# A change to a kernel

A Trainium2 kernel in raw Bass. Each change is traced through the code before it is run; then its result is given, and at the end why.

## The inputs

From the reference program:

~~~python
kernel_name = 'mk_gnn_preln_d4_gnn_r32_1f10a5'
~~~

The reference program's inputs, by name, type and shape:

~~~text
x: float32 [3125, 32]
src: int32 [53125]
dst: int32 [53125]
edge_attr_16: float32 [53125, 16]
edge_type_20: int32 [53125]
L0_gnn_V1: float32 [8, 32, 32]
L0_gnn_a1: float32 [20, 8]
L0_gnn_loop1: float32 [32, 32]
L0_gnn_b1: float32 [32]
L0_gnn_V2: float32 [8, 32, 32]
L0_gnn_a2: float32 [20, 8]
L0_gnn_loop2: float32 [32, 32]
L0_gnn_b2: float32 [32]
L2_gnn_W1f: float32 [80, 64]
L2_gnn_b1f: float32 [64]
L2_gnn_W2f: float32 [64, 32]
L2_gnn_b2f: float32 [32]
L2_gnn_W1b: float32 [80, 64]
L2_gnn_b1b: float32 [64]
L2_gnn_W2b: float32 [64, 32]
L2_gnn_b2b: float32 [32]
L2_gnn_W1n: float32 [64, 64]
L2_gnn_b1n: float32 [64]
L2_gnn_W2n: float32 [64, 32]
L2_gnn_b2n: float32 [32]
L3_gnn_Wq: float32 [32, 32]
L3_gnn_Wk: float32 [32, 32]
L3_gnn_Wv: float32 [32, 32]
L3_gnn_Wo: float32 [32, 32]
~~~

## The kernel

This version passes the check below. Parts that the changes do not touch are left out, as marked.

~~~python
from contextlib import ExitStack
import concourse.bass as bass
from concourse import mybir
ALU = mybir.AluOpType
ACT = mybir.ActivationFunctionType
F32 = mybir.dt.float32
BF16 = mybir.dt.bfloat16
F16 = mybir.dt.float16
I32 = mybir.dt.int32
U32 = mybir.dt.uint32
AX_X = mybir.AxisListType.X
P = 128
N = 3125
E = 53125
R = 20
NBASIS = 8
F = 32
FE = 16
HID = 64
HEADS, DH = 4, 8
LN_EPS = 1e-5
NB = (N + P - 1) // P
NP_ = NB * P
LAST = N - (NB - 1) * P
# ... lines 25 to 32 stand in the diff
assert EC % (SG * SB) == 0
QJ = (NB // 4) * P + LAST
NEG = -1.0e30
OW = F + HEADS
BANK = 512
class Steps:
    def __init__(self, eng, sem, base=0):
        self.eng, self.sem, self.base, self.count = eng, sem, base, 0
    def done(self, instruction):
# ... lines 42 to 47 stand in the diff
        return stack.enter_context(nc.sbuf_tensor(name, shape, dt))
    def ps(stack, name, shape, dt=F32):
        return stack.enter_context(nc.psum_tensor(name, shape, dt))
    taken = []
    def sem(stack, name):
        taken.append(stack.enter_context(nc.semaphore(name)))
        return taken[-1]
# ... lines 55 to 65 left out
    with ctx:
        d = {
            "sorted": nc.dram_tensor("sorted_edges", (T * P, REC), F32, kind="Internal").ap(),
            "messages": nc.dram_tensor("message_table", (NP_ * R, F), F32, kind="Internal").ap(),
            "nodes": nc.dram_tensor("node_table", (NP_, F), F32, kind="Internal").ap(),
            "kv": nc.dram_tensor("kv_table", (NP_, 2 * F), F32, kind="Internal").ap(),
# ... lines 72 to 99 left out
def sort_edges(nc, a, s, d, sb, ps, sem):
    with ExitStack() as st:
        stage = sb(st, "stage", [EP, EC, REC])
# ... lines 103 to 107 left out
        with ExitStack() as st2:
# ... lines 109 to 137 left out
            with nc.Block() as block:
# ... lines 139 to 175 left out
                def _(dve):
# ... lines 177 to 202 left out
                    dve.tensor_tensor(off[:], off[:], run[:, 0:NB], ALU.subtract).then_inc(cols, 1)
# ... lines 204 to 237 left out
        with ExitStack() as st2:
            sbuf = [sb(st2, f"scatter_rows{g}", [EP, SG, REC]) for g in range(SB)]
            ibuf = [sb(st2, f"scatter_index{g}", [EP, SG], U32) for g in range(SB)]
# ... lines 241 to 245 left out
            with nc.Block() as block:
# ... lines 247 to 262 left out
                def _(act):
                    def copies(i, first):
                        for g in range(SB):
                            if not first:
                                act.wait_ge(sent[g], i * (16 * SG))
                            act.copy(sbuf[g][:], stage[:, bass.ds((i * SB + g) * SG, SG), :]).then_inc(rows_ready, 1)
# ... lines 269 to 273 left out
                def _(dve):
                    def copies(i, first):
                        for g in range(SB):
                            if not first:
                                dve.wait_ge(sent[g], i * (16 * SG))
                            dve.tensor_copy(ibuf[g][:], row[:, bass.ds((i * SB + g) * SG, SG)]).then_inc(index_ready, 1)
# ... lines 280 to 289 left out
    with ExitStack() as st:
        f = sb(st, "index_scratch", [P, T])
        back = sem(st, "records_back")
        vs = sem(st, "index_steps")
# ... lines 294 to 305 left out
def norm_vector(dve, s, v, ln_var, ln_std):
# ... lines 307 to 314 left out
    dve.tensor_scalar(stat[:, 1, :], stat[:, 0, :], 1.0 / F, LN_EPS, ALU.mult, ALU.add).then_inc(ln_var, 1)
    dve.wait_ge(ln_std, 1)
    v.done(dve.reciprocal(stat[:, 3, :], stat[:, 2, :]))
    v.done(dve.scalar_tensor_tensor(out=h3, in0=c3, scalar=0.0, in1=bc(3), op0=ALU.max, op1=ALU.mult))
# ... lines 319 to 321 left out
def transpose_nodes(pe, s, pt, h_ready, turned, taken):
    pe.wait_ge(h_ready, 1)
    for c in range((NB + 3) // 4):
# ... lines 325 to 329 left out
        last.then_inc(turned, 1)
def copy_transposed(eng, copy, s, pt, turned, taken):
    for c in range((NB + 3) // 4):
        n = min(4 * P, NP_ - 4 * P * c)
        eng.wait_ge(turned, c + 1)
        copy(s["hT"][0:F, 4 * P * c:4 * P * c + n], pt[c % 2][0:F, 0:n]).then_inc(taken, 1)
TURNS = (NB + 3) // 4
def table_stage(nc, a, s, d, sb, ps, sem, st, layer):
# ... lines 338 to 344 left out
    py = [[ps(st, f"p_message{layer}{i}{j}", [P, BANK]) for j in range(2)] for i in range(2)]
    x_in, x_zeroed, w_in, wstep, w_ready = (sem(st, f"{n}{layer}") for n in ("x_in", "x_zeroed", "w_in", "wsteps", "w_ready"))
    h_ready, vs, ln_var, ln_std = (sem(st, f"{n}{layer}") for n in ("h_ready", "vsteps", "ln_var", "ln_std"))
    turned, taken, made = (sem(st, f"{n}{layer}") for n in ("turned", "taken", "messages_made"))
    got = [sem(st, f"message_copied{layer}{j}") for j in range(2)]
    out = [sem(st, f"message_out{layer}{i}") for i in range(2)]
    def sp_part(sp):
        sp.dma_start(V[:], a[f"L0_gnn_V{layer}"].rearrange("b i o -> i b o")).then_inc(w_in, 16)
        sp.dma_start(coef[:], a[f"L0_gnn_a{layer}"].rearrange("(z r) b -> z (r b)", z=1)
                     .to_broadcast([F, R * NBASIS])).then_inc(w_in, 16)
# ... lines 355 to 364 left out
    def pool_part(pool):
# ... lines 366 to 375 left out
        pool.sem_inc(w_ready, 1)
    def dve_part(dve):
# ... lines 378 to 383 left out
        dve.sem_inc(h_ready, 1)
# ... lines 385 to 390 left out
    def act_part(act):
        if layer == 1:
            norm_scalar(act, s, ln_var, ln_std)
        for b in range(NB):
# ... lines 395 to 397 left out
            act.copy(y[b % 2][:, half:2 * half], py[b % 2][1][:, 0:half]).then_inc(got[1], 1)
# ... lines 399 to 406 left out
                    pe.wait_ge(got[j], b - 1)
            for j in range(2):
                last = pe.matmul(py[b % 2][j][:, 0:half], s["hT"][0:F, b * P:(b + 1) * P],
                                 w2[:, j * half:(j + 1) * half], start=True, stop=True)
            last.then_inc(made, 1)
# ... lines 412 to 430 stand in the diff
                                out=rows[b][:, t, :], out_offset=None, in_=table,
                                in_offset=bass.IndirectOffsetOnAxis(ap=ibuf[b][:, t:t + 1], axis=0))\
# ... lines 433 to 441 stand in the diff
                            last = dve.tensor_scalar(hot[b][:, t, :], s["iota"][:],
                                                     s["rec"][:, bass.ds(g * G + t, 1), DSTL], None, ALU.is_equal)
# ... lines 444 to 458 stand in the diff
                                             start=False, stop=True, skip_group_check=True)
                        last.then_inc(used, 1)
            if "sp" in parts:
                @block.sync
                def _(sp):
# ... lines 464 to 468 left out
def relational_layers(nc, a, s, d, sb, ps, sem):
    def layer(k, after):
        with ExitStack() as st0:
# ... lines 472 to 484 left out
            add_up_pass(nc, s, sb, ps, sem, f"rel{k}", d["messages"], s["idx_msg"], init, after)
# ... lines 486 to 502 left out
def residual_norm(nc, s, d, sb, ps, sem, tag, acc):
    with ExitStack() as st:
        vs, ln_var, ln_std, h_ready, h_out = (sem(st, f"{n}_{tag}") for n in
                                              ("res_steps", "ln_var", "ln_std", "h_ready", "h_out"))
        with nc.Block() as block:
            @block.vector
            def _(dve):
# ... lines 510 to 512 left out
                dve.sem_inc(h_ready, 1)
# ... lines 514 to 522 left out
def sum_layer(nc, a, s, d, sb, ps, sem):
    with ExitStack() as st0:
        zeros = sb(st0, "sum_zeros", [1, BANK])
        zeroed = sem(st0, "sum_zeroed")
        def init(st, acc):
            def pe_part(pe):
                pe.wait_ge(zeroed, 1)
# ... lines 530 to 533 left out
        with nc.Block() as block:
            @block.vector
            def _(dve):
                dve.memset(zeros[:], 0.0).then_inc(zeroed, 1)
# ... lines 538 to 541 left out
def flow_layer(nc, a, s, d, sb, ps, sem):
    XW = 2 * F + FE + 1
    with ExitStack() as st:
        W1 = sb(st, "flow_w1", [XW, 2 * HID])
        W2 = sb(st, "flow_w2", [2 * HID, 2 * F])
        b2 = sb(st, "flow_b2", [P, 2 * F])
# ... lines 548 to 555 left out
        w_in, w_zero = sem(st, "flow_weights_in"), sem(st, "flow_w2_zeroed")
        with ExitStack() as st2:
            iotaj = sb(st2, "iota_j", [P, QJ], F16)
            srcj = sb(st2, "source_j", [P, T])
            qm = sb(st2, "source_q_mask", [P, T, 4], BF16)
# ... lines 561 to 588 stand in the diff
                    w1f, w1b = a["L2_gnn_W1f"], a["L2_gnn_W1b"]
                    for rows, frm, bwd in ((0, F, 0), (F, 0, F)):
                        sp.dma_start(W1[rows:rows + F, 0:HID], w1f[frm:frm + F, :]).then_inc(w_in, 16)
                        sp.dma_start(W1[rows:rows + F, HID:2 * HID], w1b[bwd:bwd + F, :]).then_inc(w_in, 16)
                    sp.dma_start(W1[2 * F:2 * F + FE, 0:HID], w1f[2 * F:2 * F + FE, :]).then_inc(w_in, 16)
                    sp.dma_start(W1[2 * F:2 * F + FE, HID:2 * HID], w1b[2 * F:2 * F + FE, :]).then_inc(w_in, 16)
                    sp.dma_start(W1[XW - 1:XW, 0:HID], to_row(a["L2_gnn_b1f"], HID)).then_inc(w_in, 16)
                    sp.dma_start(W1[XW - 1:XW, HID:2 * HID], to_row(a["L2_gnn_b1b"], HID)).then_inc(w_in, 16)
                    sp.dma_start(b2[:, 0:F], to_row(a["L2_gnn_b2f"], F).to_broadcast([P, F])).then_inc(w_in, 16)
                    sp.dma_start(b2[:, F:2 * F], to_row(a["L2_gnn_b2b"], F).to_broadcast([P, F])).then_inc(w_in, 16)
# ... lines 599 to 603 left out
                    sp.dma_start(W2[0:HID, 0:F], a["L2_gnn_W2f"]).then_inc(w_in, 16)
                    sp.dma_start(W2[HID:2 * HID, F:2 * F], a["L2_gnn_W2b"]).then_inc(w_in, 16)
# ... lines 606 to 611 left out
                def _(dve):
                    v = Steps(dve, vs)
                    dve.memset(W2[:], 0.0).then_inc(w_zero, 1)
# ... lines 615 to 623 left out
                    v.done(dve.tensor_scalar(si2[:], si2[:], 3, None, ALU.bitwise_and))
                    v.done(dve.tensor_copy(sf[:], si2[:]))
                    for q in range(4):
                        dve.scalar_tensor_tensor(out=qm[:, :, q], in0=sf[:], scalar=float(q), in1=s["rec"][:, :, ONE],
                                                 op0=ALU.is_equal, op1=ALU.mult)
# ... lines 629 to 669 stand in the diff
                        v.done(dve.tensor_tensor(rest[b][:], mb, parts[b][:, :, 0, :], ALU.subtract))
                        v.done(dve.tensor_copy(parts[b][:, :, 1, :], rest[b][:]))
                        assert v.count == MS
                        dve.tensor_tensor(parts[b][:, :, 2, :], rest[b][:], parts[b][:, :, 1, :], ALU.subtract)\
                            .then_inc(msg_ready, 1)
                        dve.wait_ge(msg_ready, g + 1)
                        for k in range(3):
                            last = dve.tensor_tensor(
                                S[b][:, :, k, :].rearrange("p t (q f) -> p t q f", q=4),
# ... lines 679 to 784 stand in the diff
            px = [ps(st2, f"p_node{i}", [P, BANK]) for i in range(2)]
            po = ps(st2, "p_node_out", [P, 2 * BANK])
            vs, b_ready, b_turned, b_taken, t_turned, t_taken, h_done, h_ready, o_done, ln_var, ln_std, x_ready, h_out = (
                sem(st2, f"node_{n}") for n in ("steps", "back_ready", "back_turned", "back_taken", "turned", "taken",
                                                "hidden_done", "hidden_ready", "out_done", "ln_var", "ln_std",
                                                "x_ready", "h_out"))
            with nc.Block() as block:
                @block.vector
                def _(dve):
                    v = Steps(dve, vs)
                    dve.tensor_copy(back[:], accB[:, 0:QJ]).then_inc(b_ready, 1)
# ... lines 796 to 802 left out
                    for c in range(TURNS):
                        n = min(4, NB - 4 * c) * P
                        dve.wait_ge(t_turned, c + 1)
                        if c >= 2:
                            dve.wait_ge(h_done, c - 1)
                        dve.tensor_copy(FT[c % 2][:, 0:n], px[c % 2][0:2 * F, 0:n]).then_inc(t_taken, 1)
                    dve.wait_ge(o_done, 1)
# ... lines 810 to 813 left out
                def _(act):
                    for c in range(TURNS):
                        n = min(4, NB - 4 * c) * P
                        act.wait_ge(h_done, c + 1)
# ... lines 818 to 824 left out
                def _(pe):
# ... lines 826 to 840 left out
                    for c in range(TURNS):
# ... lines 842 to 847 left out
                        pe.matmul(po[0:HID, (c % 2) * BANK:(c % 2) * BANK + n], Wn1[:], FT[c % 2][:, 0:n],
                                  start=True, stop=True).then_inc(h_done, 1)
# ... lines 850 to 854 left out
                    last.then_inc(o_done, 1)
def attention_layer(nc, a, s, d, out, sb, ps, sem):
    with ExitStack() as st:
        q = sb(st, "att_q", [P, NB * F])
        Wo = sb(st, "att_wo", [F, F])
        tmax = sb(st, "tile_max", [P, T, HEADS])
        O = sb(st, "tile_sums", [P, T, OW])
        w_in = sem(st, "att_weights_in")
        with ExitStack() as st2:
# ... lines 864 to 867 left out
            turned, taken, q_done, q_taken, kv_out, kv_taken, h_ready, w_sent = (
                sem(st2, f"att_{n}") for n in
                ("turned", "taken", "qkv_done", "q_taken", "kv_out", "kv_taken", "h_ready", "w_sent"))
            with nc.Block() as block:
# ... lines 872 to 881 left out
                def _(dve):
                    dve.sem_inc(h_ready, 1)
# ... lines 884 to 894 left out
                def _(pe):
# ... lines 896 to 898 left out
                    for c in range(TURNS):
                        if c >= 2:
                            pe.wait_ge(q_taken, c - 1)
                            pe.wait_ge(kv_taken, c - 1)
                        for b in range(4 * c, min(4 * c + 4, NB)):
                            last = pe.matmul(pp[c % 2][:, 3 * F * (b % 4):3 * F * (b % 4 + 1)],
# ... lines 905 to 924 stand in the diff
            pP = ps(st2, "p_att_parts", [P, 2 * BANK], BF16)
            pR = [ps(st2, f"p_att_scores{t}", [P, BANK]) for t in range(G)]
            pO = ps(st2, "p_att_sums", [P, BANK])
            (indexed, hot_ready, go, ot_done, ot_copied, q_done, vs, parts_ready, parts_turned, parts_copied,
             score_done, max_ready, rows_done, gap_ready, e_ready, msg_ready, o_done, o_copied, pre, max_kept, go_pe) = (
                sem(st2, f"attp_{n}") for n in
# ... lines 931 to 937 stand in the diff
                    pool.memset(pick[:], 0.0).then_inc(pre, 1)
                    pool.wait_ge(pre, 1)
                    n = 1
                    for k in range(3):
                        for t in range(G):
                            v = pick[:, t * HEADS:(t + 1) * HEADS, :]
                            pool.affine_select(out=v, in_=v, compare_op=ALU.not_equal, fill=1.0,
                                               base=-((t * 3 + k) * HEADS), pattern=[[-1, HEADS], [0, P]],
                                               channel_multiplier=1).then_inc(pre, 1)
# ... lines 947 to 960 stand in the diff
                                    out=KV[b][:, t, :], out_offset=None, in_=d["kv"],
                                    in_offset=bass.IndirectOffsetOnAxis(ap=ibuf[b][:, t:t + 1], axis=0))\
# ... lines 963 to 978 stand in the diff
                        v.done(dve.tensor_reduce(sc[b][:].rearrange("p t h -> p (t h)"),
                                                 prod[:].rearrange("p t (h e) -> p (t h) e", e=DH), AX_X, ALU.add))
# ... lines 981 to 1041 stand in the diff
                            c = pe.snap(regs[t], min_val=0, max_val=(NB - 1) * F)
# ... lines 1043 to 1054 stand in the diff
                            pe.matmul(r, s["identb"][:], away[b][:, t, :].unsqueeze(1).to_broadcast([P, HEADS, P]),
                                      start=True, stop=False, skip_group_check=True)
                            for h in range(HEADS):
# ... lines 1058 to 1083 stand in the diff
            dblk = sb(st2, "tile_blocks", [1, T + 1])
            edge = sb(st2, "block_edges", [1, 2 * T])
            m1 = sb(st2, "max_so_far", [P, HEADS, T])
            m2 = sb(st2, "max_of_block", [P, HEADS, T])
            w = sb(st2, "tile_weight", [P, T, HEADS])
# ... lines 1089 to 1095 left out
            vs, e_ready, rep, gap, wexp, weighed, summed, att_ready, turned, taken, o_done, x_ready, x_out = (
                sem(st2, f"join_{n}") for n in ("steps", "edges_ready", "replicated", "gap_ready", "exp_ready",
# ... lines 1098 to 1101 left out
            with nc.Block() as block:
                @block.vector
                def _(dve):
# ... lines 1105 to 1111 left out
                    dve.tensor_copy(edge[:, T:2 * T - 1], edge[:, 1:T]).then_inc(e_ready, 1)
# ... lines 1113 to 1123 left out
                    dve.tensor_tensor(w[:], tmax[:], m2[:].rearrange("p h t -> p t h"), ALU.subtract).then_inc(gap, 1)
                    dve.wait_ge(wexp, 1)
                    for lo in range(0, T, T // 2):
# ... lines 1127 to 1129 left out
                        dve.tensor_tensor(O[:, sl, F:OW], O[:, sl, F:OW], w[:, sl], ALU.mult).then_inc(weighed, 1)
# ... lines 1131 to 1138 left out
                    for c in range(TURNS):
                        n = min(4, NB - 4 * c) * P
                        dve.wait_ge(turned, c + 1)
                        dve.tensor_copy(aT[:, 4 * P * c:4 * P * c + n], pe_[c % 2][0:F, 0:n]).then_inc(taken, 1)
                    dve.wait_ge(o_done, 1)
                    dve.tensor_tensor(s["x"][:], po[:, 0:NB * F], s["x"][:], ALU.add).then_inc(x_ready, 1)
                @block.scalar
                def _(act):
                    act.wait_ge(gap, 1)
                    act.activation(w[:], w[:], ACT.Exp).then_inc(wexp, 1)
                @block.tensor
                def _(pe):
# ... lines 1151 to 1155 left out
                    regs = [pe.alloc_register(f"join_col{t}") for t in range(G)]
# ... lines 1157 to 1168 left out
                    for c in range(TURNS):
# ... lines 1170 to 1174 left out
                        last.then_inc(turned, 1)
# ... lines 1176 to 1179 left out
                    last.then_inc(o_done, 1)
# ... lines 1181 to 1205 left out
~~~

## The check

Each version is built for the chip and then run in the instruction-level simulator with its race detector on. The run must end, and the outputs must be finite and agree with the reference within bounds. A version can fail by a data race, a semaphore race, a deadlock, NaN or inf, wrong values, a read of memory that it has not written, or a refusal by the build. The simulator fills memory that was never written with NaN and refuses most reads of bytes that still belong to an earlier tile.

## Change 1, to the kernel above

~~~diff
--- before.py
+++ after.py
@@ -25,8 +25,10 @@
 EP, EC = 125, 425
 assert EP * EC == E
 G = 4
-T = ((E - NB) // P + NB + 2 * G - 1) // (2 * G) * (2 * G)
+BUFS = 4
+T = ((E - NB) // P + NB + BUFS * G - 1) // (BUFS * G) * (BUFS * G)
 NG = T // G
+ROUNDS = NG // BUFS
 ONE, DSTL, SRC, TYPE, REC = FE, FE + 1, FE + 2, FE + 3, FE + 4
 SG = 5
 SB = 5
@@ -42,6 +44,18 @@
         instruction.then_inc(self.sem, 1)
         self.count += 1
         self.eng.wait_ge(self.sem, self.base + self.count)
+def pipeline(eng, step, lag):
+    for k in range(BUFS):
+        step(0, k)
+    with eng.Fori(1, ROUNDS) as i:
+        for k in range(BUFS):
+            step(i, k)
+    for k in range(lag):
+        step(ROUNDS, k)
+def stage(function, i, k, behind, *more):
+    i, k = i + (k - behind) // BUFS, (k - behind) % BUFS
+    if not isinstance(i, int) or 0 <= i < ROUNDS:
+        function(i, i * BUFS + k, k, *more)
 def build(nc, a, out):
     ctx = ExitStack()
     def sb(stack, name, shape, dt=F32):
@@ -412,19 +426,19 @@
     return {"sp": sp_part, "pool": pool_part, "dve": dve_part, "act": act_part, "pe": pe_part}
 def add_up_pass(nc, s, sb, ps, sem, name, table, index, init, finish):
     with ExitStack() as st:
-        rows = [sb(st, f"{name}_rows{b}", [P, G, F]) for b in range(2)]
-        ibuf = [sb(st, f"{name}_index{b}", [P, G], U32) for b in range(2)]
-        hot = [sb(st, f"{name}_onehot{b}", [P, G, P]) for b in range(2)]
+        rows = [sb(st, f"{name}_rows{b}", [P, G, F]) for b in range(BUFS)]
+        ibuf = [sb(st, f"{name}_index{b}", [P, G], U32) for b in range(BUFS)]
+        hot = [sb(st, f"{name}_onehot{b}", [P, G, P]) for b in range(BUFS)]
         acc = ps(st, f"{name}_acc", [P, 2 * BANK])
-        gathered = [sem(st, f"{name}_gathered{b}") for b in range(2)]
+        gathered = [sem(st, f"{name}_gathered{b}") for b in range(BUFS)]
         indexed, hot_ready, used, go = (sem(st, f"{name}_{n}") for n in ("indexed", "onehot_ready", "used", "waits"))
         parts = init(st, acc)
         with nc.Block() as block:
             @block.gpsimd
             def _(pool):
-                with pool.Fori(0, NG // 2) as it:
-                    for b in range(2):
-                        pool.wait_ge(indexed, it * 2 + b + 1)
+                with pool.Fori(0, ROUNDS) as i:
+                    for b in range(BUFS):
+                        pool.wait_ge(indexed, i * BUFS + b + 1)
                         pool.sem_inc(go, 1)
                         for t in range(G):
                             pool.indirect_dma_start(
@@ -433,9 +447,9 @@
                                 .then_inc(gathered[b], 16)
             @block.vector
             def _(dve):
-                with dve.Fori(0, NG // 2) as it:
-                    for b in range(2):
-                        g = it * 2 + b
+                with dve.Fori(0, ROUNDS) as i:
+                    for b in range(BUFS):
+                        g = i * BUFS + b
                         dve.wait_ge(used, g + 1)
                         dve.tensor_copy(ibuf[b][:], index[:, bass.ds(g * G, G)]).then_inc(indexed, 1)
                         for t in range(G):
@@ -444,15 +458,15 @@
                         last.then_inc(hot_ready, 1)
             @block.tensor
             def _(pe):
-                pe.sem_inc(used, 2)
+                pe.sem_inc(used, BUFS)
                 parts["pe"](pe)
                 regs = [pe.alloc_register(f"{name}_col{t}") for t in range(G)]
-                with pe.Fori(0, NG // 2) as it:
-                    for b in range(2):
-                        g = it * 2 + b
+                with pe.Fori(0, ROUNDS) as i:
+                    for b in range(BUFS):
+                        g = i * BUFS + b
                         pe.load(regs, s["dcol"][0:1, 0, bass.ds(g * G, G)])
                         pe.wait_ge(hot_ready, g + 1)
-                        pe.wait_ge(gathered[b], it * (16 * G) + 16 * G)
+                        pe.wait_ge(gathered[b], i * (16 * G) + 16 * G)
                         for t in range(G):
                             col = pe.snap(regs[t], min_val=0, max_val=(NB - 1) * F)
                             last = pe.matmul(acc[:, bass.ds(col, F)], hot[b][:, t, :], rows[b][:, t, :],
@@ -561,28 +575,28 @@
             si = sb(st2, "source_int", [P, T], I32)
             si2 = sb(st2, "source_int2", [P, T], I32)
             sf = sb(st2, "source_q", [P, T])
-            ibuf = [sb(st2, f"flow_index{b}", [P, G], U32) for b in range(2)]
-            hot = [sb(st2, f"flow_onehot{b}", [P, G, P]) for b in range(2)]
-            X = [sb(st2, f"flow_x{b}", [P, G, XW]) for b in range(2)]
+            ibuf = [sb(st2, f"flow_index{b}", [P, G], U32) for b in range(BUFS)]
+            hot = [sb(st2, f"flow_onehot{b}", [P, G, P]) for b in range(BUFS)]
+            X = [sb(st2, f"flow_x{b}", [P, G, XW]) for b in range(BUFS)]
             OT = sb(st2, "flow_onehot_turned", [P, G, P])
             XT = sb(st2, "flow_x_turned", [XW, G * P])
             H = sb(st2, "flow_hidden", [2 * HID, G * P])
-            M = [sb(st2, f"flow_messages{b}", [P, G, 2 * F]) for b in range(2)]
-            rest = [sb(st2, f"flow_rest{b}", [P, G, F]) for b in range(2)]
-            parts = [sb(st2, f"flow_parts{b}", [P, G, 3, F], BF16) for b in range(2)]
-            S = [sb(st2, f"flow_by_q{b}", [P, G, 3, 4 * F], BF16) for b in range(2)]
-            J = [sb(st2, f"flow_onehot_j{b}", [P, G, QJ], BF16) for b in range(2)]
+            M = [sb(st2, f"flow_messages{b}", [P, G, 2 * F]) for b in range(BUFS)]
+            rest = [sb(st2, f"flow_rest{b}", [P, G, F]) for b in range(BUFS)]
+            parts = [sb(st2, f"flow_parts{b}", [P, G, 3, F], BF16) for b in range(BUFS)]
+            S = [sb(st2, f"flow_by_q{b}", [P, G, 3, 4 * F], BF16) for b in range(BUFS)]
+            J = [sb(st2, f"flow_onehot_j{b}", [P, G, QJ], BF16) for b in range(BUFS)]
             pOT = ps(st2, "p_onehot_turned", [P, BANK])
             pXT = ps(st2, "p_x_turned", [P, BANK])
             pH = ps(st2, "p_hidden", [P, BANK])
-            pQM = ps(st2, "p_dst_and_messages", [P, BANK])
+            pQ = ps(st2, "p_dst_rows", [P, BANK])
             (const, vs, indexed, hot_ready, used, go, ot_done, ot_copied, q_done, q_copied, ea_copied, xt_done,
-             xt_copied, h_done, hid_ready, m_done, ms, msg_ready, s_ready, pre, zeroed) = (
+             xt_copied, h_done, hid_ready, m_done, ms, msg_ready, s_ready, m_taken, j_ready) = (
                 sem(st2, f"flow_{n}") for n in
                 ("const", "steps", "indexed", "hot_ready", "used", "waits", "ot_done", "ot_copied", "q_done",
                  "q_copied", "ea_copied", "xt_done", "xt_copied", "h_done", "hid_ready", "m_done", "mstep",
-                 "msg_ready", "s_ready", "prepared", "zeroed"))
-            gathered = [sem(st2, f"flow_gathered{b}") for b in range(2)]
+                 "msg_ready", "s_ready", "m_taken", "j_ready"))
+            gathered = [sem(st2, f"flow_gathered{b}") for b in range(BUFS)]
             with nc.Block() as block:
                 @block.sync
                 def _(sp):
@@ -629,41 +643,40 @@
             with nc.Block() as block:
                 @block.gpsimd
                 def _(pool):
-                    with pool.Fori(0, NG // 2) as it:
-                        for b in range(2):
-                            pool.wait_ge(indexed, it * 2 + b + 1)
+                    with pool.Fori(0, ROUNDS) as i:
+                        for b in range(BUFS):
+                            pool.wait_ge(indexed, i * BUFS + b + 1)
                             pool.sem_inc(go, 1)
                             for t in range(G):
                                 pool.indirect_dma_start(
                                     out=X[b][:, t, 0:F], out_offset=None, in_=d["nodes"],
                                     in_offset=bass.IndirectOffsetOnAxis(ap=ibuf[b][:, t:t + 1], axis=0))\
                                     .then_inc(gathered[b], 16)
-                def gathered_count(g, b):
-                    return g * (8 * G) + (16 * G - b * 8 * G)
                 @block.vector
                 def _(dve):
-                    MS = 5
-                    def indices_and_onehots(g, b):
+                    MS = 4
+                    def indices_and_onehots(i, g, b):
                         dve.wait_ge(used, g + 1)
                         dve.tensor_copy(ibuf[b][:], s["idx_src"][:, bass.ds(g * G, G)]).then_inc(indexed, 1)
                         for t in range(G):
                             last = dve.tensor_scalar(hot[b][:, t, :], s["iota"][:],
                                                      s["rec"][:, bass.ds(g * G + t, 1), DSTL], None, ALU.is_equal)
                         last.then_inc(hot_ready, 1)
-                    def source_onehots(g, b):
-                        for t in range(G):
-                            dve.tensor_scalar(J[b][:, t, :], iotaj[:], srcj[:, bass.ds(g * G + t, 1)], None,
-                                              ALU.is_equal)
-                    def destination_rows(g, b):
+                    def source_onehots(i, g, b):
+                        for t in range(G):
+                            last = dve.tensor_scalar(J[b][:, t, :], iotaj[:], srcj[:, bass.ds(g * G + t, 1)], None,
+                                                     ALU.is_equal)
+                        last.then_inc(j_ready, 1)
+                    def destination_rows(i, g, b):
                         dve.wait_ge(q_done, g + 1)
-                        dve.tensor_copy(X[b][:, :, F:2 * F], pQM[:, 0:G * F].rearrange("p (t f) -> p t f", f=F))\
+                        dve.tensor_copy(X[b][:, :, F:2 * F], pQ[:, 0:G * F].rearrange("p (t f) -> p t f", f=F))\
                             .then_inc(q_copied, 1)
-                    def messages(g, b):
+                    def messages(i, g, b):
                         v = Steps(dve, ms, g * MS)
                         dve.wait_ge(m_done, g + 1)
-                        v.done(dve.tensor_tensor(
-                            M[b][:], pQM[:, G * F:3 * G * F].rearrange("p (t f) -> p t f", f=2 * F),
-                            b2[:].unsqueeze(1).to_broadcast([P, G, 2 * F]), ALU.add))
+                        dve.tensor_tensor(M[b][:], pH[:, 0:2 * G * F].rearrange("p (t f) -> p t f", f=2 * F),
+                                          b2[:].unsqueeze(1).to_broadcast([P, G, 2 * F]), ALU.add).then_inc(m_taken, 1)
+                        dve.wait_ge(m_taken, g + 1)
                         v.done(dve.tensor_scalar(M[b][:], M[b][:], 0.0, None, ALU.max))
                         mb = M[b][:, :, F:2 * F]
                         v.done(dve.tensor_copy(parts[b][:, :, 0, :], mb))
@@ -679,106 +692,91 @@
                                 parts[b][:, :, k, :].unsqueeze(2).to_broadcast([P, G, 4, F]),
                                 qm[:, bass.ds(g * G, G), :].unsqueeze(3).to_broadcast([P, G, 4, F]), ALU.mult)
                         last.then_inc(s_ready, 1)
-                    def head():
-                        indices_and_onehots(0, 0)
-                        indices_and_onehots(1, 1)
-                        source_onehots(0, 0)
-                        destination_rows(0, 0)
-                        messages(0, 0)
-                    def step(g, b):
-                        source_onehots(g + 1, 1 - b)
-                        destination_rows(g + 1, 1 - b)
-                        messages(g + 1, 1 - b)
-                        indices_and_onehots(g + 2, b)
-                    head()
-                    with dve.Fori(0, (NG - 2) // 2) as it:
-                        for k in range(2):
-                            step(it * 2 + k, k)
-                    source_onehots(NG - 1, 1)
-                    destination_rows(NG - 1, 1)
-                    messages(NG - 1, 1)
+                    def step(i, k):
+                        stage(messages, i, k, 2)
+                        stage(destination_rows, i, k, 1)
+                        stage(indices_and_onehots, i, k, 0)
+                        stage(source_onehots, i, k, 2)
+                    pipeline(dve, step, 2)
                 @block.scalar
                 def _(act):
-                    def group(g, b):
+                    def edges(i, g, b):
                         act.wait_ge(xt_done, g + 1)
                         act.copy(X[b][:, :, 2 * F:XW], s["rec"][:, bass.ds(g * G, G), 0:FE + 1]).then_inc(ea_copied, 1)
+                    def turned(i, g, b):
                         act.wait_ge(ot_done, g + 1)
                         act.copy(OT[:].rearrange("p t e -> p (t e)"), pOT[:]).then_inc(ot_copied, 1)
-                        act.wait_ge(xt_done, g + 3)
+                        act.wait_ge(xt_done, g + 1 + BUFS)
                         act.copy(XT[:], pXT[0:XW, :]).then_inc(xt_copied, 1)
                         act.wait_ge(h_done, g + 1)
                         act.activation(H[:], pH[:], ACT.Relu).then_inc(hid_ready, 1)
-                    with act.Fori(0, NG // 2) as it:
-                        for b in range(2):
-                            group(it * 2 + b, b)
+                    def step(i, k):
+                        stage(edges, i, k, 0)
+                        stage(turned, i, k, 0)
+                    pipeline(act, step, 0)
                 @block.tensor
                 def _(pe):
-                    regs = [[pe.alloc_register(f"flow_col{b}{t}") for t in range(G)] for b in range(2)]
+                    regs = [[pe.alloc_register(f"flow_col{b}{t}") for t in range(G)] for b in range(BUFS)]
                     def col(b, t):
                         return pe.snap(regs[b][t], min_val=0, max_val=(NB - 1) * F)
-                    def turn_onehots(g, b):
+                    def turn_onehots(i, g, b):
                         pe.wait_ge(hot_ready, g + 1)
                         for t in range(G):
                             last = pe.transpose(pOT[:, t * P:(t + 1) * P], hot[b][:, t, :], s["ident"][:])
                         last.then_inc(ot_done, 1)
-                    def pick_destinations(g, b):
+                    def pick_destinations(i, g, b):
                         pe.load(regs[b], s["dcol"][0:1, 0, bass.ds(g * G, G)])
                         pe.wait_ge(ot_copied, g + 1)
                         for t in range(G):
-                            last = pe.matmul(pQM[:, t * F:(t + 1) * F], OT[:, t, :], s["h"][:, bass.ds(col(b, t), F)],
+                            last = pe.matmul(pQ[:, t * F:(t + 1) * F], OT[:, t, :], s["h"][:, bass.ds(col(b, t), F)],
                                              start=True, stop=True)
                         last.then_inc(q_done, 1)
-                    def turn_inputs(g, b):
-                        pe.wait_ge(gathered[b], gathered_count(g, b))
+                    def turn_inputs(i, g, b):
+                        pe.wait_ge(gathered[b], i * (16 * G) + 16 * G)
                         pe.wait_ge(q_copied, g + 1)
                         pe.wait_ge(ea_copied, g + 1)
                         for t in range(G):
                             last = pe.transpose(pXT[0:XW, t * P:(t + 1) * P], X[b][:, t, :], s["ident"][:])
                         last.then_inc(xt_done, 1)
-                    def first_products(g, b):
+                    def first_products(i, g, b):
                         pe.wait_ge(xt_copied, g + 1)
+                        pe.wait_ge(m_taken, g + 1)
                         pe.matmul(pH[:], W1[:], XT[:], start=True, stop=True).then_inc(h_done, 1)
-                    def second_products(g, b):
+                    def second_products(i, g, b):
                         pe.wait_ge(hid_ready, g + 1)
                         for t in range(G):
-                            last = pe.matmul(pQM[:, (G + 2 * t) * F:(G + 2 * t + 2) * F], H[:, t * P:(t + 1) * P],
-                                             W2[:], start=True, stop=True)
+                            last = pe.matmul(pH[:, 2 * t * F:2 * (t + 1) * F], H[:, t * P:(t + 1) * P], W2[:],
+                                             start=True, stop=True)
                         last.then_inc(m_done, 1)
-                    def add_up(g, b, t):
+                    def add_up(i, g, b, t):
                         if t == 0:
                             pe.wait_ge(msg_ready, g + 1)
                         pe.matmul(accF[:, bass.ds(col(b, t), F)], hot[b][:, t, :], M[b][:, t, 0:F],
                                   start=False, stop=True, skip_group_check=True)
                         if t == 0:
                             pe.wait_ge(s_ready, g + 1)
+                            pe.wait_ge(j_ready, g + 1)
                         for k in range(3):
                             for lo, hi in ((0, BANK), (BANK, QJ)):
                                 last = pe.matmul(accB[:, lo:hi], S[b][:, t, k, :],
                                                  J[b][:, t, lo:hi], start=False, stop=True, skip_group_check=True)
                         if t == G - 1:
                             last.then_inc(used, 1)
-                    pe.sem_inc(used, 2)
-                    pe.sem_inc(xt_done, 2)
+                    pe.sem_inc(used, BUFS)
+                    pe.sem_inc(xt_done, BUFS)
+                    pe.sem_inc(m_taken, 1)
                     clear_acc(pe, s, zeros, [x[:, i * BANK:(i + 1) * BANK] for x in (accF, accB) for i in range(2)])
-                    for stage in (turn_onehots, pick_destinations, turn_inputs, first_products, second_products):
-                        stage(0, 0)
-                    def step(g, b):
-                        n, c = g + 1, 1 - b
-                        turn_onehots(n, c)
-                        add_up(g, b, 0)
-                        pick_destinations(n, c)
-                        add_up(g, b, 1)
-                        turn_inputs(n, c)
-                        add_up(g, b, 2)
-                        first_products(n, c)
-                        add_up(g, b, 3)
-                        second_products(n, c)
-                    with pe.Fori(0, (NG - 2) // 2) as it:
-                        for k in range(2):
-                            step(it * 2 + k, k)
-                    step(NG - 2, 0)
-                    for t in range(G):
-                        add_up(NG - 1, 1, t)
+                    def step(i, k):
+                        stage(turn_onehots, i, k, 0)
+                        stage(add_up, i, k, 2, 0)
+                        stage(pick_destinations, i, k, 0)
+                        stage(add_up, i, k, 2, 1)
+                        stage(turn_inputs, i, k, 0)
+                        stage(add_up, i, k, 2, 2)
+                        stage(first_products, i, k, 0)
+                        stage(add_up, i, k, 2, 3)
+                        stage(second_products, i, k, 0)
+                    pipeline(pe, step, 2)
         with ExitStack() as st2:
             FT = [sb(st2, f"flow_total_turned{i}", [2 * F, 4 * P]) for i in range(2)]
             HT = sb(st2, "node_hidden", [HID + 1, TURNS * 4 * P])
@@ -905,20 +903,20 @@
                                              s["hT"][0:F, b * P:(b + 1) * P], Wp[:], start=True, stop=True)
                         last.then_inc(q_done, 1)
         with ExitStack() as st2:
-            ibuf = [sb(st2, f"att_index{b}", [P, G], U32) for b in range(2)]
-            hot = [sb(st2, f"att_onehot{b}", [P, G, P]) for b in range(2)]
-            KV = [sb(st2, f"att_kv_rows{b}", [P, G, 2 * F]) for b in range(2)]
-            OT = [sb(st2, f"att_onehot_turned{b}", [P, G, P]) for b in range(2)]
-            away = [sb(st2, f"att_mask{b}", [P, G, P], BF16) for b in range(2)]
+            ibuf = [sb(st2, f"att_index{b}", [P, G], U32) for b in range(BUFS)]
+            hot = [sb(st2, f"att_onehot{b}", [P, G, P]) for b in range(BUFS)]
+            KV = [sb(st2, f"att_kv_rows{b}", [P, G, 2 * F]) for b in range(BUFS)]
+            OT = [sb(st2, f"att_onehot_turned{b}", [P, G, P]) for b in range(BUFS)]
+            away = [sb(st2, f"att_mask{b}", [P, G, P], BF16) for b in range(BUFS)]
             prod = sb(st2, "att_products", [P, G, F])
-            sc = [sb(st2, f"att_scores{b}", [P, G, HEADS]) for b in range(2)]
+            sc = [sb(st2, f"att_scores{b}", [P, G, HEADS]) for b in range(BUFS)]
             rest = sb(st2, "att_scores_rest", [P, G, HEADS])
             part = sb(st2, "att_score_parts", [P, G, 3, HEADS], BF16)
-            partT = [sb(st2, f"att_parts_turned{b}", [3 * G * HEADS, P], BF16) for b in range(2)]
+            partT = [sb(st2, f"att_parts_turned{b}", [3 * G * HEADS, P], BF16) for b in range(BUFS)]
             pick = sb(st2, "att_pick", [3 * G * HEADS, G * HEADS, P], BF16)
             gap = sb(st2, "att_gap", [P, G, HEADS])
-            msg = [sb(st2, f"att_messages{b}", [P, G, OW]) for b in range(2)]
-            tm = [sb(st2, f"att_tile_max{b}", [P, G, HEADS]) for b in range(2)]
+            msg = [sb(st2, f"att_messages{b}", [P, G, OW]) for b in range(BUFS)]
+            tm = [sb(st2, f"att_tile_max{b}", [P, G, HEADS]) for b in range(BUFS)]
             negb = sb(st2, "att_mask_bias", [P, 1])
             pOT = ps(st2, "p_att_onehot", [P, BANK])
             pQ = ps(st2, "p_att_rows", [P, BANK])
@@ -931,7 +929,7 @@
                 ("indexed", "hot_ready", "waits", "ot_done", "ot_copied", "q_done", "steps", "parts_ready",
                  "parts_turned", "parts_copied", "score_done", "max_ready", "rows_done", "gap_ready", "e_ready",
                  "msg_ready", "o_done", "o_copied", "prepared", "max_kept", "tensor_waits"))
-            gathered = [sem(st2, f"att_gathered{b}") for b in range(2)]
+            gathered = [sem(st2, f"att_gathered{b}") for b in range(BUFS)]
             with nc.Block() as block:
                 @block.gpsimd
                 def _(pool):
@@ -947,14 +945,12 @@
                             n += 1
                             pool.wait_ge(pre, n)
                     pool.memset(negb[:], NEG)
-            def gathered_count(g, b):
-                return g * (8 * G) + (16 * G - b * 8 * G)
             with nc.Block() as block:
                 @block.gpsimd
                 def _(pool):
-                    with pool.Fori(0, NG // 2) as it:
-                        for b in range(2):
-                            pool.wait_ge(indexed, it * 2 + b + 1)
+                    with pool.Fori(0, ROUNDS) as i:
+                        for b in range(BUFS):
+                            pool.wait_ge(indexed, i * BUFS + b + 1)
                             pool.sem_inc(go, 1)
                             for t in range(G):
                                 pool.indirect_dma_start(
@@ -963,16 +959,17 @@
                                     .then_inc(gathered[b], 16)
                 @block.vector
                 def _(dve):
-                    VS = 6
-                    def indices_and_onehots(g, b):
+                    VS = 5
+                    def indices_and_onehots(i, g, b):
                         dve.wait_ge(o_done, g + 1)
                         dve.tensor_copy(ibuf[b][:], s["idx_src"][:, bass.ds(g * G, G)]).then_inc(indexed, 1)
                         for t in range(G):
                             last = dve.tensor_scalar(hot[b][:, t, :], s["iota"][:],
                                                      s["rec"][:, bass.ds(g * G + t, 1), DSTL], None, ALU.is_equal)
                         last.then_inc(hot_ready, 1)
-                    def scores(g, b, v):
-                        dve.wait_ge(gathered[b], gathered_count(g, b))
+                    def scores(i, g, b):
+                        v = Steps(dve, vs, g * VS)
+                        dve.wait_ge(gathered[b], i * (16 * G) + 16 * G)
                         dve.wait_ge(q_done, g + 1)
                         v.done(dve.tensor_tensor(prod[:], pQ[:, 0:G * F].rearrange("p (t f) -> p t f", f=F),
                                                  KV[b][:, :, 0:F], ALU.mult))
@@ -981,61 +978,71 @@
                         v.done(dve.tensor_copy(part[:, :, 0, :], sc[b][:]))
                         v.done(dve.tensor_tensor(rest[:], sc[b][:], part[:, :, 0, :], ALU.subtract))
                         v.done(dve.tensor_copy(part[:, :, 1, :], rest[:]))
+                        assert v.count == VS
                         dve.tensor_tensor(part[:, :, 2, :], rest[:], part[:, :, 1, :], ALU.subtract)\
                             .then_inc(parts_ready, 1)
-                    def maxima(g, b, v):
+                    def maxima(i, g, b):
+                        dve.wait_ge(max_kept, g + 1)
                         for t in range(G):
                             dve.wait_ge(score_done, g * G + t + 1)
                             last = dve.tensor_reduce(tm[b][:, t, :], pR[t][:].rearrange("p (h e) -> p h e", h=HEADS),
                                                      AX_X, ALU.max)
                         last.then_inc(max_ready, 1)
-                    def messages(g, b, v):
+                    def gaps(i, g, b):
                         dve.wait_ge(rows_done, g + 1)
-                        dve.tensor_tensor(gap[:], sc[b][:], pQ[:, G * F:G * (F + HEADS)]
-                                          .rearrange("p (t h) -> p t h", h=HEADS), ALU.subtract).then_inc(gap_ready, 1)
+                        dve.tensor_tensor(gap[:], sc[b][:], pO[:, 0:G * HEADS].rearrange("p (t h) -> p t h", h=HEADS),
+                                          ALU.subtract).then_inc(gap_ready, 1)
+                    def messages(i, g, b):
                         dve.wait_ge(e_ready, g + 1)
                         dve.tensor_tensor(msg[b][:, :, 0:F].rearrange("p t (h e) -> p t h e", e=DH),
                                           KV[b][:, :, F:2 * F].rearrange("p t (h e) -> p t h e", e=DH),
                                           msg[b][:, :, F:OW].unsqueeze(3).to_broadcast([P, G, HEADS, DH]), ALU.mult)\
                             .then_inc(msg_ready, 1)
-                    def group(g, b):
-                        v = Steps(dve, vs, g * 5)
-                        indices_and_onehots(g, b)
-                        scores(g, b, v)
-                        maxima(g, b, v)
-                        messages(g, b, v)
-                    with dve.Fori(0, NG // 2) as it:
-                        for b in range(2):
-                            group(it * 2 + b, b)
+                    def step(i, k):
+                        stage(maxima, i, k, 3)
+                        stage(scores, i, k, 2)
+                        stage(gaps, i, k, 3)
+                        stage(indices_and_onehots, i, k, 0)
+                        stage(messages, i, k, 3)
+                    pipeline(dve, step, 3)
                 @block.scalar
                 def _(act):
-                    def group(g, b):
+                    def masks(i, g, b):
                         act.wait_ge(ot_done, g + 1)
                         flat = lambda x: x[:].rearrange("p t e -> p (t e)")
                         act.copy(flat(OT[b]), pOT[:]).then_inc(ot_copied, 1)
                         act.activation(flat(away[b]), pOT[:], ACT.Identity, scale=-NEG, bias=negb[:, 0:1])\
                             .then_inc(ot_copied, 1)
+                    def parts(i, g, b):
                         act.wait_ge(parts_turned, g + 1)
                         act.copy(partT[b][:], pP[0:3 * G * HEADS, 0:P]).then_inc(parts_copied, 1)
-                        act.wait_ge(max_ready, g + 1)
-                        act.copy(tmax[:, bass.ds(g * G, G), :], tm[b][:])
+                    def exponentials(i, g, b):
                         act.wait_ge(gap_ready, g + 1)
                         act.activation(msg[b][:, :, F:OW], gap[:], ACT.Exp).then_inc(e_ready, 1)
-                        act.wait_ge(o_done, g + 3)
+                    def keep_maxima(i, g, b):
+                        act.wait_ge(max_ready, g + 1)
+                        act.copy(tmax[:, bass.ds(g * G, G), :], tm[b][:]).then_inc(max_kept, 1)
+                    def keep_sums(i, g, b):
+                        act.wait_ge(o_done, g + 1 + BUFS)
                         act.copy(O[:, bass.ds(g * G, G), :].rearrange("p t w -> p (t w)"), pO[:, 0:G * OW])\
                             .then_inc(o_copied, 1)
-                    with act.Fori(0, NG // 2) as it:
-                        for b in range(2):
-                            group(it * 2 + b, b)
+                    act.sem_inc(max_kept, BUFS)
+                    def step(i, k):
+                        stage(parts, i, k, 1)
+                        stage(exponentials, i, k, 2)
+                        stage(masks, i, k, 0)
+                        stage(keep_maxima, i, k, 2)
+                        stage(keep_sums, i, k, 2)
+                    pipeline(act, step, 2)
                 @block.tensor
                 def _(pe):
                     regs = [pe.alloc_register(f"att_col{t}") for t in range(G)]
-                    def turn_onehots(g, b):
+                    def turn_onehots(i, g, b):
                         pe.wait_ge(hot_ready, g + 1)
                         for t in range(G):
                             last = pe.transpose(pOT[:, t * P:(t + 1) * P], hot[b][:, t, :], s["ident"][:])
                         last.then_inc(ot_done, 1)
-                    def pick_q(g, b):
+                    def pick_q(i, g, b):
                         pe.load(regs, s["dcol"][0:1, 0, bass.ds(g * G, G)])
                         pe.wait_ge(ot_copied, g * 2 + 2)
                         for t in range(G):
@@ -1043,12 +1050,12 @@
                             last = pe.matmul(pQ[:, t * F:(t + 1) * F], OT[b][:, t, :], q[:, bass.ds(c, F)],
                                              start=True, stop=True)
                         last.then_inc(q_done, 1)
-                    def turn_parts(g, b):
+                    def turn_parts(i, g, b):
                         pe.wait_ge(parts_ready, g + 1)
                         pe.sem_inc(go_pe, 1)
                         pe.transpose(pP[0:3 * G * HEADS, 0:P], part[:].rearrange("p t k h -> p (t k h)"),
                                      s["identb"][:]).then_inc(parts_turned, 1)
-                    def masked_scores(g, b):
+                    def masked_scores(i, g, b):
                         pe.wait_ge(parts_copied, g + 1)
                         for t in range(G):
                             r = pR[t][:].rearrange("p (h e) -> p h e", h=HEADS)
@@ -1058,26 +1065,29 @@
                                 last = pe.matmul(r[:, h, :], pick[:, t * HEADS + h, :], partT[b][:],
                                                  start=False, stop=True, skip_group_check=True)
                             last.then_inc(score_done, 1)
-                    def pick_maxima(g, b):
+                    def pick_maxima(i, g, b):
                         pe.wait_ge(max_ready, g + 1)
-                        for t in range(G):
-                            last = pe.matmul(pQ[:, G * F + t * HEADS:G * F + (t + 1) * HEADS], OT[b][:, t, :],
+                        pe.wait_ge(o_copied, g + 1)
+                        for t in range(G):
+                            last = pe.matmul(pO[:, t * HEADS:(t + 1) * HEADS], OT[b][:, t, :],
                                              tm[b][:, t, :], start=True, stop=True)
                         last.then_inc(rows_done, 1)
-                    def add_up(g, b):
+                    def add_up(i, g, b):
                         pe.wait_ge(msg_ready, g + 1)
-                        pe.wait_ge(o_copied, g + 1)
                         for t in range(G):
                             last = pe.matmul(pO[:, t * OW:(t + 1) * OW], hot[b][:, t, :], msg[b][:, t, :],
                                              start=True, stop=True)
                         last.then_inc(o_done, 1)
-                    pe.sem_inc(o_done, 2)
+                    pe.sem_inc(o_done, BUFS)
                     pe.sem_inc(o_copied, 1)
-                    with pe.Fori(0, NG // 2) as it:
-                        for b in range(2):
-                            g = it * 2 + b
-                            for stage in (turn_onehots, pick_q, turn_parts, masked_scores, pick_maxima, add_up):
-                                stage(g, b)
+                    def step(i, k):
+                        stage(masked_scores, i, k, 2)
+                        stage(pick_q, i, k, 1)
+                        stage(pick_maxima, i, k, 2)
+                        stage(turn_parts, i, k, 1)
+                        stage(turn_onehots, i, k, 0)
+                        stage(add_up, i, k, 2)
+                    pipeline(pe, step, 2)
         with ExitStack() as st2:
             begin = sb(st2, "block_begins", [P, T])
             end = sb(st2, "block_ends", [P, T])
~~~

### Trace

1. The diff, hunk by hunk.
- Constants: BUFS=4, T rounded to a multiple of 16, ROUNDS=NG//BUFS; T sizes many SBUF tiles.
- `pipeline` and `stage`: prologue of 4 steps with i=0, `Fori(1, ROUNDS)`, then `lag` steps with i=ROUNDS.
- `add_up_pass`: rows, ibuf, hot and gathered go from 2 to 4; `used` is seeded with BUFS.
- Flow: ibuf, hot, X, M, rest, parts, S, J become 4; pQM splits into pQ, with the messages moving into pH; `m_taken` and `j_ready` are new; all queues are reordered.
- Attention: ibuf, hot, KV, OT, away, sc, partT, msg, tm become 4; row maxima move from pQ to pO; `max_kept` is used; all queues are reordered.

2. Constants. N=3125 gives NB=25, NP_=3200, LAST=53, QJ=6*128+53=821. (53125-25)//128=414, and 414+25=439. The old T is (439+7)//8*8=440; the new one is (439+15)//16*16=448. NG=112, ROUNDS=28. `range(0, T, T // 2)` steps by 224, which divides 448. T=439 tiles are the maximum needed, so the extra tiles are padding, as one was before.

3. `stage` name. In `sort_edges` a local `stage = sb(...)` shadows the module function only there. The old loop variable `stage` in flow and attention is removed. In attention, `parts` and `messages` are local functions. In flow's scalar block, `turned` is local. In flow `parts` remains the list, used by messages as `parts[b]`. The helper passes `function(i, i*BUFS+k, k, *more)`, and every function takes (i, g, b); `add_up` takes t. For k=0, behind=2: (k-2)//4=-1, so i-1 and slot 2. At i=0 that is -1 and is skipped. In the epilogue i=28, k=0 gives 27, slot 2, g=110; k=1 gives 111. With behind 0 the epilogue gives i=28 and is skipped. Inside Fori the index is not an int and all run. Good.

4. Lags. Flow dve uses lag 2 with maximum behind 2. Attention dve uses 3 with behind 3. Attention act and pe use 2 with behind 2. Flow act uses 0 with behind 0. Each stage runs 112 times.

5. Flow space, as far as printed. J per buffer is 4*821*2=6568 bytes; two more add 13136. S: 4*3*128*2=3072, two more 6144. hot: 2048, two more 4096. X: 4*81*4=1296, two more 2592. M: 1024, two more 2048. parts 768, two more 1536. rest 512, two more 1024. ibuf adds 32. Growth is about 30.6 KB. Known totals: J 26272, S 12288, hot 8192, X 5184, M 4096, parts 3072, rest 2048, OT/XT/H 6144, iotaj 1642, srcj/si/si2/sf 7168, qm 3584: near 80 KB. Persistent: rec 448*20*4=35840, h/x/hT about 3200+3200+12800, dcol about 3584, index tables about 1792 each. The sum is near 150 KB of 208, so no refusal is visible. Attention: hot, OT 8192 each, away 4096, KV 4096, pick 16*128*2=4096, tmax 7168, O 448*36*4=64512, hence about 110 KB plus persistent: about 175 KB. It fits; the left-out join stage adds m1, m2, w (7168 each) beside O, after the pass buffers are freed.

6. PSUM banks. Flow: pOT, pXT, pH, pQ are 4, accF and accB 2 each: 8, as before. Attention: pOT, pQ, pP (2*512 bf16 = one bank), pR 4, pO: 8.

7. Flow dve order, step k: messages(g-2), destination_rows(g-1), indices(g), source_onehots(g-2). Flow pe: turn(g), add(g-2,0), pick(g), add 1, turn_inputs(g), add 2, first(g), add 3, second(g). Does pe at g block on dve? turn(0) needs hot_ready 1, from dve step 0. pick(0) needs ot_copied from act. turn_inputs(0) needs q_copied 1: dve step 1 begins with destination_rows(0), waiting q_done 1. Done. ea_copied 1: act edges(0) waits xt_done>=1 with seed 4. first(0): xt_copied 1, m_taken 1 (seed). second(0) waits hid_ready 1 and increments m_done to 1. pe step 1 turn(1) needs hot_ready 2: dve step 1 indices(1), after destination_rows(0). pe first(1) needs m_taken 2: dve step 2 starts with messages(0), needing m_done 1, and dve reaches step 2 after indices(1) (seed used 4>=2). It increments m_taken. pe turn_inputs(1) needs q_copied 2 from dve step 2 after messages(0). pe step 2: turn(2) needs hot_ready 3 from dve step 2 after destination_rows(1), which needs q_done 2: fine. add_up(0,0) needs msg_ready 1, s_ready 1, j_ready 1: dve step 2's last item, source_onehots(0). It waits on nothing. indices(4) needs used 5, that is add_up(0) complete at pe step 2 t=3, after first(2), which needs m_taken 3: dve step 3 messages(1), before step 4. first(2) follows add_up(0,2), and turn_inputs(2) needs q_copied 3, from dve step 3. No cycle. The end: dve k=0 epilogue does messages(110), destination_rows(111), source(110); pe step 111 turn_inputs(111) needs q_copied 112, from that; first(111) needs m_taken 112, messages(110) as its 111th plus seed. Good. add_up(110) matches.

8. Flow act: edges(g), turned(g) with `xt_done >= g+5`, meaning turn_inputs(g) done with seed 4. edges(g) needs xt_done>=g+1, turn_inputs(g-4) done: X[b] free of its old reader. The gather into X[b] slot is ordered by indexed, which follows used>=g+1 seeded 4, so add_up(g-4) done. Does that imply turn_inputs(g-4) read X done? pe order yes. DVE write to X[b] at F:2F follows q_done(g), which is after turn_inputs(g-4) in pe.

9. Flow PSUM sharing: pH first(g) written after m_taken g+1, so messages(g-1) has read. second(g) overwrites pH after hid_ready(g), so Relu has read. pH bank: act reading vs pe: h_done. pQ: pick(g) writes after dve read of g-1? pick(g) is after turn_inputs(g-1), which waited q_copied g. Good. pOT: turn(g) after pick(g-1), which waited ot_copied g. OT: act writes OT(g) after ot_done g+1, issued by pe after pick(g-1); matmul completes in program order. XT: act writes after xt_done(g), after first(g-1). H: after h_done(g), after second(g-1). pXT: turn_inputs(g) after first(g-1) waited xt_copied g. Good.

10. J and S WAR: source_onehots(g-2) writes J[b]; add_up(g-6) read it; indices(g-2), earlier on dve, waited used>=g-1, so add_up(g-6) is done. M, parts, S, rest likewise. M in-place DVE: m_taken wait then. `Steps(dve, ms, g*MS)`: v.done calls: max, copy part0, subtract, copy part1: 4 = MS. Base g*4. m_taken wait by dve `g+1` with seed 1: the seed makes count g+2 after messages(g). So `dve.wait_ge(m_taken, g + 1)` is met for g=0 by the seed alone, before the add finishes, if pe's seed has arrived; m_done 1 implies it has. At g=1 m_taken is already 2 from seed plus messages(0); again the wait is already passed. Thus the following `tensor_scalar(M[b][:], M[b][:], 0.0, None, ALU.max)` reads M with no wait on the add that writes it.

11. Does anything else close it? Lines in that stretch: the add with `.then_inc(m_taken, 1)`, the wait, the max. No step semaphore remains on the add, since MS fell from 5 to 4. The Trainium skill's Vector engine page says the drain does not make a same-engine read-after-write safe without a semaphore. Is the seed printed? `pe.sem_inc(m_taken, 1)`: yes. `first_products(0)` needs m_taken>=1 with nothing taken, consistent with a seed of one. So the wait must read g+2 to cover the add, and it reads g+1. The race holds on every trip.

12. Attention, briefly. dve: maxima(g-3), scores(g-2), gaps(g-3), indices(g), messages(g-3). pe: masked(g-2), pick_q(g-1), pick_maxima(g-2), turn_parts(g-1), turn(g), add(g-2). pe turn_parts(0) at step 1 needs scores(0), dve step 2, past indices(1): fine. masked(0) at step 2 needs parts(0), act step 1, fine; dve step 3 maxima(0) needs scores, fine; indices(2) sits in dve step 2. pick_q(1) overwrites pQ after turn_parts(0) waited scores(0). pick_maxima uses pO after o_copied, and add(g) after msg_ready, after gaps. VS=5 matches five done calls. tm is held by max_kept. No fault met.

13. Weighing. The m_taken wait is a certain unordered read-after-write on M in flow's first message group, which comes before attention. The detector should report a data race; a semaphore race is a lesser reading, since the wait is monotone and its increments are chained. Values would be stale only as a consequence.

Verdict before the run: it fails with a data race (chance of passing: 4 in 100).

### Result

The version failed with a data race.

~~~text
RaceCondition: Single-core race (core 0)
READ(flow_messages0) without proper synchronization with prior op WRITE(flow_messages0) which is DVE instruction #1968, but this READ is only synchronized with DVE instructions through #1962.
Prior Instruction I-3179 : DVE TensorTensor wait:S[flow_m_done]>=1 out=[dt.float32@flow_messages0_set:[[256, 128], [1, 256]]] in=[dt.float32@p_hidden_set:[[512, 128], [1, 256]], dt.float32@flow_b2_set:[[64, 128], [0, 4], [1, 64]]] op=AluOpType.add  update:S[flow_m_taken]++1
Current Instruction I-3181 : DVE TensorScalarPtr wait:S[flow_m_taken]>=1 out=[dt.float32@flow_messages0_set:[[256, 128], [1, 256]]] in=[dt.float32@flow_messages0_set:[[256, 128], [1, 256]], 0] op0=AluOpType.max reverse0=False op1=AluOpType.bypass reverse1=False apply_transpose=False is_tensor_scalar_addr=False is_scalar_tensor_tensor=False is_tensor_tensor_scan=False negate_second_output=False  update:S[flow_mstep]++1
~~~

## Trying a fix

Step 10 found it. I-3179 is the add into `flow_messages0`, I-3181 the `ALU.max`, whose wait `S[flow_m_taken]>=1` the seed `pe.sem_inc(m_taken, 1)` alone meets. The vector wait must count the seed and g + 1 adds. The tensor wait g + 1 is right.

~~~diff
--- before.py
+++ after.py
@@ -677,5 +677,5 @@
                         dve.tensor_tensor(M[b][:], pH[:, 0:2 * G * F].rearrange("p (t f) -> p t f", f=2 * F),
                                           b2[:].unsqueeze(1).to_broadcast([P, G, 2 * F]), ALU.add).then_inc(m_taken, 1)
-                        dve.wait_ge(m_taken, g + 1)
+                        dve.wait_ge(m_taken, g + 2)
                         v.done(dve.tensor_scalar(M[b][:], M[b][:], 0.0, None, ALU.max))
                         mb = M[b][:, :, F:2 * F]
~~~

After the add of group g, `m_taken` stands at g + 2, so the max waits for exactly that add. The last add brings 113, which the last wait asks for, so no deadlock arises. `first_products` keeps its count. No space changes. The remaining risk is a second fault in the attention pass, which the first run never reached, or in left-out lines that depend on T = 448; the printed attention waits recount cleanly. Chance of passing: 87 in 100.

The patched version passed the check.

The patched version passed, which bears out the seed count and shows no second fault in the simulator; it was not run on a chip. The patch cures the fault: the max now waits for its own group's add. It gives up no part of the change and no overlap between engines, since the max needs that add's result. The printed code shows no other place to mend.

## Why change 1 failed

The rule comes from the code's semaphore arithmetic: a wait must count the seed together with the increments it relies on. Before the change the add stood inside `v.done(...)`, with `MS = 5`, so an unseeded step semaphore ordered it.

A chip could be harmed too: the Trainium skill's Vector engine page says its drain does not make a same-engine read-after-write safe, with stale reads measured. This kernel on a chip was not run.

The trace in hindsight. The forecast before the first run was right, by the true cause, and step 10 decided it.

Step 1 is false in "all queues are reordered" for flow: the Pool loop and the ScalarE order (edges copy, OT, XT, Relu) stay as they were, and only buffer counts and the helper change. It is false for attention too, where the Pool loop keeps its order and only its buffer count changes.

Recounting T=448, ROUNDS=28, J at 26272 bytes, both counts of eight PSUM banks and VS=5 confirms them. The patched version settles the doubts about deadlock, space and attention for the simulator. Step 5's persistent tables and totals rested on left-out lines.

To carry over. When a wait for an instruction's result uses a semaphore that is also seeded, count the seed together with the increments that the wait relies on, and check that the waited value cannot be reached without the increment of the producer or another increment that shows the producer complete. This matters when a wait is moved from a private step semaphore to a seeded one, as here.
